# A change to a kernel

A Trainium2 kernel in raw Bass. Each change is traced through the code before it is run; then its result is given, and at the end why.

## The inputs

From the reference program:

~~~python
kernel_name = 'mk_flamingo_gated_d1_seqx_r4_9f9e9b'
~~~

The reference program's inputs, by name, type and shape:

~~~text
x: float32 [4, 1024, 256]
ctx_1024: float32 [4, 154, 256]
g_xattn: float32 [1]
g_ffn: float32 [1]
L0_xattn_Wq: float32 [256, 256]
L0_xattn_bq: float32 [256]
L0_xattn_Wk: float32 [256, 256]
L0_xattn_bk: float32 [256]
L0_xattn_Wv: float32 [256, 256]
L0_xattn_bv: float32 [256]
L0_xattn_Wo: float32 [256, 256]
L0_xattn_bo: float32 [256]
L0_ffn_W1: float32 [256, 1024]
L0_ffn_b1: float32 [1024]
L0_ffn_A1: float32 [3, 256, 8]
L0_ffn_B1: float32 [3, 8, 1024]
L0_ffn_R1: float32 [256, 3]
L0_ffn_W2: float32 [1024, 256]
L0_ffn_b2: float32 [256]
L0_ffn_A2: float32 [3, 1024, 8]
L0_ffn_B2: float32 [3, 8, 256]
L0_ffn_R2: float32 [1024, 3]
~~~

## The kernel

This version passes the check below. Parts that the changes do not touch are left out, as marked.

~~~python
from contextlib import ExitStack
import numpy as np
import concourse.bass as bass
from concourse import mybir
F32 = mybir.dt.float32
F32R = mybir.dt.float32r
ACT = mybir.ActivationFunctionType
ALU = mybir.AluOpType
AX = mybir.AxisListType
B, T, E, S, H = 4, 1024, 256, 154, 16
D = E // H
HID, NE, R = 1024, 3, 8
P = 128
CH = 512
UB = T // CH
TT = CH // P
FT = E // P
HT = HID // P
NG = H // 2
NQ = H // 4
SR = S - P
ZC = 28
NL = NE * R
W2N = E + ZC
HR = 64
KM = 6
LR = 96
EPS = 1e-5
DSEL = 16
class Count:
    def __init__(self, sem, per):
        self.sem, self.per = sem, per
    def at(self, n, k=None):
        return self.per * n + (self.per if k is None else k)
def build(nc, x, ctx_in, wq, wkv, wo, w1, w2, a1, lora, tables, turns, out):
    with ExitStack() as stack:
        def sb(name, shape, dt=F32):
            return stack.enter_context(nc.sbuf_tensor(name, shape, dt))
        def count(name, per):
            return Count(stack.enter_context(nc.semaphore(name)), per)
# ... lines 41 to 49 left out
        o_t = heads_t[:, :, :, :].rearrange("p (f g) c r -> p f g (c r)", g=2)
        qT = sb("qT", [P, NG, CH], F32R)
        max_t = sb("max_t", [P, TT, 2, H // 2], F32R)
        max_f = split[0:H // 2, NQ * 512:].rearrange("p (f t) -> p f t", f=2)
# ... lines 54 to 72 left out
        ks = sb("ks", [P, 2, NG, P], F32R)
        zero = sb("zero", [2 * NG, CH], F32R)
        ctx_sb, k_rc, k_ev, k_rs = x_ln[:, 0:2, :], x_ln[:, 0:2, :], x_ln[:, 2:4, :], xn[:, 0:2, :]
        ctxT = sb("ctxT", [P, FT, S])
        tab = sb("tab", [P, tables.shape[1]])
        turn = sb("turn", [P, UB, 2, CH])
        ident_r = sb("ident_r", [P, P], F32R)
        ln_s = sb("ln_s", [P, 2, TT, 6])
        ln_m = sb("ln_m", [P, 2, TT, 2])
# ... lines 82 to 100 left out
        def cols(n):
            nonlocal o
            o += n
            return tab[:, o - n:o]
# ... lines 105 to 108 left out
        psX = stack.enter_context(nc.psum_tensor("psX", [P, 4, CH], F32))
        psF = stack.enter_context(nc.psum_tensor("psF", [P, 3, CH], F32))
        psO = stack.enter_context(nc.psum_tensor("psO", [P, CH], F32))
        def pv_bank(g):
            return psF[:, g // 2, :] if g % 2 else psO[:, :]
        def hidden_bank(d, m):
            if d is LAST:
                return (psX[:, 0, :], psX[:, 1, :], psF[:, 0, :], psF[:, 1, :],
                        psF[:, 2, :], psX[:, 2, :], psX[:, 3, :], psX[:, 0, :])[m]
            return psX[:, 2, :] if m == 1 else psF[:, m % 3 if m else 1, :]
        def out_bank(d, k):
            if d is LAST:
                return (psX[:, 1, :], psF[:, 0, :], psF[:, 1, :], psF[:, 2, :])[k]
            if d is LAST - 1 and k == 3:
                return psX[:, 2, :]
            return psF[:, F_OF_K[k], :]
        x_loaded = count("x_loaded", 16)
        x1_loaded = [count(f"x1_loaded{u}", 16) for u in range(2)]
        ctx_loaded = count("ctx_loaded", 32)
        tab_loaded = count("tab_loaded", 16)
        wkv_loaded = count("wkv_loaded", 16)
        w_loaded = {n: count(f"{n}_loaded", 16) for n in ("wq", "wo", "w1", "w2a", "w2b", "lora1", "lora2")}
        a1_loaded = count("a1_loaded", 16)
        w_hi = {n: count(f"{n}_hi", 1) for n in w_loaded}
        w_lo = {n: count(f"{n}_lo", 1) for n in w_loaded}
        const_p = count("const_p", 1)
        const_v = count("const_v", 1)
        gate_ready = count("gate_ready", 1)
        gbo_ready = count("gbo_ready", 1)
        ln1_stat, ln1_agg = count("ln1_stat", TT), count("ln1_agg", TT)
        ln1_eps, ln1_rstd, ln1_out = count("ln1_eps", 1), count("ln1_rstd", 2), count("ln1_out", TT)
        ln2_stat, ln2_agg = count("ln2_stat", TT), count("ln2_agg", TT)
        ln2_eps, ln2_rstd = count("ln2_eps", 1), count("ln2_rstd", 2)
        ln2_out_a, ln2_out_v = count("ln2_out_a", TT // 2), count("ln2_out_v", TT // 2)
        xb_ready = count("xb_ready", 1)
        xT_ps, xT_lo_s = count("xT_ps", FT), count("xT_lo_s", FT)
        xT_hi_a, xT_hi_v = count("xT_hi_a", 1), count("xT_hi_v", 1)
        x2T_ps, x2T_hi_s, x2T_lo_s = count("x2T_ps", FT), count("x2T_hi_s", FT), count("x2T_lo_s", FT)
        q_ps, q_prod, q_rot = count("q_ps", 2), count("q_prod", 4), count("q_rot", 2)
        q_hi, q_lo, q_rows = count("q_hi", 2), count("q_lo", 2), count("q_rows", 112)
        turn_loaded = count("turn_loaded", 16)
        max_ps, max_red = count("max_ps", TT * NG // 2), count("max_red", TT * NG // 2)
        maxT_ps = count("maxT_ps", 2)
        maxT_s, max_rows = ([count(f"{n}{f}", per) for f in range(2)] for n, per in (("maxT_s", 1), ("max_rows", 32)))
        sc_ps, sc_exp = count("sc_ps", 10), count("sc_exp", 10)
        pv_ps, pv_t = count("pv_ps", NQ), count("pv_t", NQ)
        den_inv, o_norm = count("den_inv", 2), count("o_norm", 2)
        o_back, o_hi, o_lo = count("o_back", 2), count("o_hi", 2), count("o_lo", 2)
        wo_ps, x1_s = count("wo_ps", 2), count("x1_s", 2)
        z1_ps, g1_v, g1_e = count("z1_ps", 1), count("g1_v", 9), count("g1_e", 1)
        z1T_ps, z1T_s = count("z1T_ps", 1), count("z1T_s", 1)
        w1_ps, w1_hi_s = count("w1_ps", HT), count("h_hi_s", HT)
        w1_lo_v, w1_lo_p, w1_f = (count(n, len(POOLED)) for n in ("h_lo_v", "h_lo_p", "h_f"))
        w2_ps = count("w2_ps", TT)
        g2_c, g2_v, g2_e = count("g2_c", TT), count("g2_v", 16), count("g2_e", 2)
        z2T_ps, z2T_s = count("z2T_ps", 2), count("z2T_s", 2)
        y_ps, y_out, stored = count("y_ps", TT), count("y_out", TT), count("stored", 16)
        ctxT_ps, ctxT_s = count("ctxT_ps", 1), count("ctxT_s", 1)
        k_ps, k_evac = count("k_ps", 1), count("k_evac", 2)
        v_ps, v_evac = count("v_ps", 1), count("v_evac", 5)
        k_rot, k_split = count("k_rot", 4), count("k_split", 2)
        km_ps, km_v, km_a = count("km_ps", 3), count("km_v", 4), count("km_a", 5)
        x_d = x.rearrange("b (u p k) e -> b u p k e", u=UB, k=TT)
        out_d = out.rearrange("b (u p k) e -> b u p k e", u=UB, k=TT)
        q6, q7 = probs[:, 6, :], probs[:, 7, :]
        flat_h = heads_t[:, :, :, :].rearrange("p a b c -> p (a b c)")
        x1_0, x1_1 = (x1[:, u, :, :].rearrange("p k e -> p (k e)") for u in range(UB))
        n_w2 = (HT - 1) * W2N
        staged = {"wq": q6, "wo": x1_1[:, 0:2 * E], "w1": flat_h, "w2a": flat_h[:, 0:n_w2],
                  "w2b": q6[:, 0:W2N], "lora1": x1_0[0:LR, :], "lora2": q7[0:LR, 256:256 + E]}
        ident_0 = q7[:, 128:256]
        ctx_0 = probs_r[:, 3, :].rearrange("p (a e) -> p a e", a=2)
        halves = {n: [t[:, :, :].rearrange("p a b -> p (a b)") for t in pair] for n, pair in
                  {"w1": (w1_hi, w1_lo), "wo": (wo_hi, wo_lo), "w2": (w2_hi, w2_lo),
                   "wq": (wq_hi, wq_lo)}.items()}
        halves["w2a"], halves["w2b"] = ([t[:, 0:n_w2] for t in halves["w2"]], [t[:, n_w2:] for t in halves["w2"]])
        halves["lora1"], halves["lora2"] = ([t, t[64:LR, :]] for t in (lora_sb[:, 0:HID], lora_sb[:, HID:HID + E]))
        def low_args(n):
            hi, lo = halves[n]
            if n in ("lora1", "lora2"):
                return dict(out=lo, in0=staged[n][64:LR, :], in1=hi[64:LR, :].bitcast(F32), op=ALU.subtract)
            return dict(out=lo, in0=staged[n], in1=hi.bitcast(F32), op=ALU.subtract)
        def q_dst(t, s):
            return qT[2 * t + s::8, :, :].bitcast(F32)
        h_f = heads_t[:, :, :, :].rearrange("p a b c -> p a (b c)")
        block = stack.enter_context(nc.Block())
        @block.sync
        def _(sp):
            sp.dma_start(x_ln[:, :, :], x_d[0, 0]).then_inc(x_loaded.sem, 16)
            def stage(n, src):
                sp.dma_start(staged[n], src).then_inc(w_loaded[n].sem, 16)
            stage("wq", wq)
            sp.dma_start(turn[:, 0], turns[0]).then_inc(turn_loaded.sem, 16)
            sp.dma_start(tab[:, :], tables).then_inc(tab_loaded.sem, 16)
            sp.dma_start(ctx_0[:, 0, :], ctx_in[0, 0:P]).then_inc(ctx_loaded.sem, 16)
            sp.dma_start(ctx_0[0:SR, 1, :], ctx_in[0, P:S]).then_inc(ctx_loaded.sem, 16)
            stage("w1", w1)
            sp.dma_start(wkv_sb[:, :, :], wkv.rearrange("(f p) n -> p f n", p=P)).then_inc(wkv_loaded.sem, 16)
            stage("wo", wo)
            sp.dma_start(a1_sb[:, :, :], a1.rearrange("p (f z) -> p f z", f=FT)).then_inc(a1_loaded.sem, 16)
            stage("lora1", lora[:, 0:HID])
            stage("lora2", lora[:, HID:HID + E])
            def rows_of_queries(c):
                for s in range(2):
                    sp.wait_ge(q_hi.sem, q_hi.at(c, s + 1))
                    sp.dma_start(q_dst(0, s), probs[:, 4 + s, :]).then_inc(q_rows.sem, 16)
                sp.dma_start(qT[KM::HR, :, :].bitcast(F32), zero[:, :].bitcast(F32)).then_inc(q_rows.sem, 16)
                for s in range(2):
                    sp.wait_ge(q_lo.sem, q_lo.at(c, s + 1))
                    sp.dma_start(q_dst(1, s), probs[:, s, :]).then_inc(q_rows.sem, 16)
            def rows_of_maxima(c):
                for f in range(2):
                    sp.wait_ge(maxT_s[f].sem, maxT_s[f].at(c))
                    for hh in range(2):
                        sp.dma_start(qT[HR * hh + KM:HR * hh + KM + 1, 4 * f:4 * f + 4, :].bitcast(F32),
                                     max_f[4 * hh:4 * hh + 4, f, :].bitcast(F32)).then_inc(max_rows[f].sem, 16)
            sp.wait_ge(const_v.sem, 1)
            rows_of_queries(0)
            sp.wait_ge(w_lo["w1"].sem, 1)
            stage("w2a", w2[:, 0:n_w2])
            sp.wait_ge(w_lo["wq"].sem, 1)
            stage("w2b", w2[:, n_w2:n_w2 + W2N])
            sp.dma_start(turn[:, 1], turns[1]).then_inc(turn_loaded.sem, 16)
            rows_of_maxima(0)
            for c in range(1, B * UB):
                rows_of_queries(c)
                rows_of_maxima(c)
        @block.gpsimd
        def _(pool):
            nc.gpsimd.memset(ident_0, 0.0).then_inc(const_p.sem, 1)
            pool.wait_ge(const_p.sem, 1)
            nc.gpsimd.affine_select(out=ident_0, in_=ident_0, compare_op=ALU.not_equal, fill=1.0,
                                    base=0, pattern=[[-1, P]], channel_multiplier=1).then_inc(const_p.sem, 1)
            nc.gpsimd.memset(half[:, :], -0.5).then_inc(const_p.sem, 1)
            nc.gpsimd.memset(eps[:, :], EPS)
            nc.gpsimd.memset(zs[:, :, :].bitcast(F32), 0.0).then_inc(const_p.sem, 1)
            pool.wait_ge(const_p.sem, 4)
            nc.gpsimd.memset(zs[:, :, NL:NL + 1].bitcast(F32), 1.0)
            nc.gpsimd.memset(zs[:, :, 64 + NL:65 + NL].bitcast(F32), 1.0).then_inc(const_p.sem, 1)
            def rstd(which, agg, eps_s, out_s, c):
                pool.wait_ge(agg.sem, agg.at(c))
                nc.gpsimd.tensor_tensor(ln_v[:, which, :], ln_m[:, which, :, 1], eps[:, :], ALU.add)
                nc.gpsimd.tensor_scalar(ln_n[:, which, :], ln_m[:, which, :, 0], -1.0, None,
                                        ALU.mult).then_inc(eps_s.sem, 1)
                pool.wait_ge(eps_s.sem, eps_s.at(c))
                nc.gpsimd.tensor_tensor(ln_r[:, which, :], ln_v[:, which, :], half[:, :],
                                        ALU.pow).then_inc(out_s.sem, 1)
                pool.wait_ge(out_s.sem, out_s.at(c, 1))
                nc.gpsimd.tensor_tensor(ln_b[:, which, :], ln_n[:, which, :], ln_r[:, which, :],
                                        ALU.mult).then_inc(out_s.sem, 1)
            def low_blocks(d):
                for i, m in enumerate(POOLED):
                    pool.wait_ge(w1_f.sem, w1_f.at(d, i + 1))
                    nc.gpsimd.tensor_tensor(h_lo[:, m, :], h_f[:, i, :], h_hi[:, m, :].bitcast(F32),
                                            ALU.subtract).then_inc(w1_lo_p.sem, 1)
            def residual_base(b, u):
                pool.wait_ge(x1_loaded[u].sem, x1_loaded[u].at(b))
                for k in range(TT):
                    ins = nc.gpsimd.tensor_tensor(x1[:, u, k], x1[:, u, k], bo_b, ALU.add)
                ins.then_inc(xb_ready.sem, 1)
            def stage_low(n):
                pool.wait_ge(w_hi[n].sem, 1)
                nc.gpsimd.tensor_tensor(**low_args(n)).then_inc(w_lo[n].sem, 1)
            def step(b, u, first=False, last=False):
                c = 2 * b + u
                if not first:
                    rstd(1, ln2_agg, ln2_eps, ln2_rstd, c - 1)
                if first:
                    for n in ("wo", "lora1", "lora2"):
                        stage_low(n)
                        pool.wait_ge(w_lo[n].sem, 1)
                if not last:
                    rstd(0, ln1_agg, ln1_eps, ln1_rstd, c + 1)
                if first:
                    stage_low("w2a")
                    stage_low("w2b")
                else:
                    low_blocks(c - 1)
                residual_base(b, u)
            rstd(0, ln1_agg, ln1_eps, ln1_rstd, 0)
            stage_low("w1")
            pool.wait_ge(gbo_ready.sem, 1)
            step(0, 0, first=True)
            step(0, 1)
            for b in range(1, B - 1):
                step(b, 0)
                step(b, 1)
            step(B - 1, 0)
            step(B - 1, 1, last=True)
            rstd(1, ln2_agg, ln2_eps, ln2_rstd, 2 * B - 1)
        @block.scalar
        def _(act):
            def copy(out_ap, in_ap, **kw):
                return nc.scalar.activation(out_ap, in_ap, ACT.Copy, **kw)
            def stage_high(n):
                act.wait_ge(w_loaded[n].sem, 16)
                copy(halves[n][0], staged[n]).then_inc(w_hi[n].sem, 1)
            def heads_high(c, f2):
                act.wait_ge(o_back.sem, o_back.at(c, f2 + 1))
                copy(oT_hi[:, f2, :], o_t[:, f2, 1, :]).then_inc(o_hi.sem, 1)
            def store(b, u, e):
                act.wait_ge(y_out.sem, y_out.at(e))
                act.dma_start(out_d[b, u], x1[:, u]).then_inc(stored.sem, 16)
            def load(b, u, c):
                act.wait_ge(ln1_out.sem, ln1_out.at(c - 1))
                if u:
                    act.wait_ge(k_split.sem, k_split.at(b))
                act.dma_start(x_ln[:, :, :], x_d[b, u]).then_inc(x_loaded.sem, 16)
            def reload(b, u, c, full):
                if full:
                    act.wait_ge(stored.sem, stored.at(c - 2))
                else:
                    n = "wo" if u else "lora1"
                    act.wait_ge(w_lo[n].sem, 1)
                act.dma_start(x1[:, u], x_d[b, u]).then_inc(x1_loaded[u].sem, 16)
            def load_ctx(b, c):
                act.wait_ge(ln1_out.sem, ln1_out.at(c + 1))
                act.dma_start(ctx_sb[:, 0, :], ctx_in[b, 0:P]).then_inc(ctx_loaded.sem, 16)
                act.dma_start(ctx_sb[0:SR, 1, :], ctx_in[b, P:S]).then_inc(ctx_loaded.sem, 16)
            def xT_high(c):
                act.wait_ge(xT_ps.sem, xT_ps.at(c, 1))
                copy(xT_hi[:, 0, :], psF[:, 1, :]).then_inc(xT_hi_a.sem, 1)
            def x2T_high(d, bank=2):
                for f in range(FT):
                    act.wait_ge(x2T_ps.sem, x2T_ps.at(d, f + 1))
                    copy(xT_hi[:, f, :], psX[:, bank + f, :]).then_inc(x2T_hi_s.sem, 1)
            def ctx_copy(b):
                act.wait_ge(ctxT_ps.sem, ctxT_ps.at(b))
                copy(ctxT[:, :, :], psF[:, CTX_BANK[b > 0], 0:2 * S].rearrange("p (f s) -> p f s", f=FT)).then_inc(ctxT_s.sem, 1)
            def normalise(which, src, c, rstd, done, free, tiles=range(TT)):
                act.wait_ge(rstd.sem, rstd.at(c))
                if free is not None:
                    act.wait_ge(free[0].sem, free[0].at(free[1]))
                for k in tiles:
                    nc.scalar.activation(xn[:, k, :], src[:, k, :], ACT.Identity, bias=ln_b[:, which, k:k + 1],
                                         scale=ln_r[:, which, k:k + 1]).then_inc(done.sem, 1)
            def key_operands(b):
                act.wait_ge(km_ps.sem, km_ps.at(b, 2))
                for hh in range(2):
                    copy(km[:, 4:8, hh, 0:P], psX[:, 3, :].rearrange("p (g s) -> p g s", g=4),
                         scale=mask[:, hh:hh + 1]).then_inc(km_a.sem, 1)
                act.wait_ge(km_ps.sem, km_ps.at(b, 3))
                rest = psO[:, 0:NG * 32].rearrange("p (g s) -> p g s", g=NG)[:, :, 0:SR]
                diagonal = kr[:, :, :].rearrange("p r (c z) -> p r c z", z=P + 32)
                halves_r = rest.rearrange("p (r c) s -> p r c s", r=2)
                copy(diagonal[0:HR, :, :, 0:SR], halves_r[0:HR]).then_inc(km_a.sem, 1)
                copy(diagonal[HR:P, :, 0:2, HR:HR + SR], halves_r[HR:P, :, 0:2]).then_inc(km_a.sem, 1)
                copy(kr[HR:P, :, 2 * P:2 * P + 320].rearrange("p r (c z) -> p r c z", z=P + 32)[:, :, :, 0:SR],
                     halves_r[HR:P, :, 2:4]).then_inc(km_a.sem, 1)
            def q_high(c, first):
                if not first:
                    act.wait_ge(pv_ps.sem, pv_ps.at(c - 1))
                for s in range(2):
                    act.wait_ge(q_rot.sem, q_rot.at(c, s + 1))
                    copy(qh[:, s, :], q_c[:, s, :]).then_inc(q_hi.sem, 1)
                for s in range(2):
                    act.wait_ge(q_hi.sem, q_hi.at(c, s + 1))
                    act.dma_start(q_dst(2, s), probs[:, 4 + s, :]).then_inc(q_rows.sem, 16)
            def relu(d, m):
                act.wait_ge(w1_ps.sem, w1_ps.at(d, m + 1))
                nc.scalar.activation(h_hi[:, m, :], hidden_bank(d, m), ACT.Relu).then_inc(w1_hi_s.sem, 1)
                if m in POOLED and d is not LAST:
                    i = POOLED.index(m)
                    if i == 0:
                        act.wait_ge(o_lo.sem, o_lo.at(d))
                    nc.scalar.activation(h_f[:, i, :], hidden_bank(d, m), ACT.Relu).then_inc(w1_f.sem, 1)
            def maxima_copy(c):
                act.wait_ge(maxT_ps.sem, maxT_ps.at(c, 1))
                copy(max_f[:, 0, :], psO[0:H // 2, :], scale=-1.0).then_inc(maxT_s[0].sem, 1)
            def gate2_exp(e, pr):
                act.wait_ge(g2_v.sem, g2_v.at(e, 8 * pr + 2))
                nc.scalar.activation(zex[:, 2 * pr:2 * pr + 2], zsh[:, 2 * pr:2 * pr + 2],
                                     ACT.Exp).then_inc(g2_e.sem, 1)
            def gate2_copy(e, pr):
                act.wait_ge(z2T_ps.sem, z2T_ps.at(e, pr + 1))
                copy(zT[:, 256 * pr:256 * pr + 256], psO[0:LR, 0:256]).then_inc(z2T_s.sem, 1)
            def gate1_exp(d):
                act.wait_ge(g1_v.sem, g1_v.at(d, 3))
                nc.scalar.activation(zex[:, :, :], zsh[:, :, :], ACT.Exp).then_inc(g1_e.sem, 1)
            def gate1_copy(d):
                act.wait_ge(z1T_ps.sem, z1T_ps.at(d))
                copy(zT[:, :], psO[0:LR, :]).then_inc(z1T_s.sem, 1)
            def step(b, u, first=False, second=False, last=False):
                c = 2 * b + u
                d, e = c - 1, c - 2
                full = not first and not second
                if full and not last:
                    load(b + u, 1 - u, c + 1)
                if second:
                    heads_high(d, 1)
                q_high(c, first)
                if first:
                    load(0, 1, 1)
                elif not second:
                    heads_high(d, 1)
                if u == 0:
                    key_operands(b)
# ... lines 406 to 416 left out
                if not first:
                    gate1_exp(d)
                    gate1_copy(d)
                    for m in range(HT):
                        relu(d, m)
                        if m == 3:
                            maxima_copy(c)
                            if full:
                                store(b - 1, u, e)
                        if m == 5 and not last:
                            normalise(0, x_ln, c + 1, ln1_rstd, ln1_out, (x2T_ps, d))
                else:
# ... lines 429 to 432 left out
                reload(b, u, c, full)
                if u == 1 and not last:
                    load_ctx(b + 1, c)
                if first:
                    for n in ("w2b", "lora2"):
                        act.wait_ge(w_lo[n].sem, 1)
                for i, (kind, n) in enumerate(SCORE_STEPS):
# ... lines 440 to 446 left out
                    nc.scalar.activation(dst, psX[:, 2 * (i % 2):2 * (i % 2) + 2, :], ACT.Exp).then_inc(sc_exp.sem, 1)
                    if i == 2 and not last:
                        xT_high(c + 1)
                    if i == 4 and not last and u == 1:
                        ctx_copy(b + 1)
                heads_high(c, 0)
# ... lines 453 to 489 left out
        def _(dve):
            V = nc.vector
            def tile_stats(which, src, stat, tiles):
                for k in tiles:
                    V.bn_stats(ln_s[:, which, k, :], src[:, k, :]).then_inc(stat.sem, 1)
            def aggregate(which, c, stat, agg):
                dve.wait_ge(stat.sem, stat.at(c))
                V.memset(pace[:, :], 0.0)
                for k in range(TT):
                    V.bn_aggr(ln_m[:, which, k, :], ln_s[:, which, k, :]).then_inc(agg.sem, 1)
            def ln1_stats(c):
                dve.wait_ge(x_loaded.sem, x_loaded.at(c))
                tile_stats(0, x_ln, ln1_stat, range(TT))
                aggregate(0, c, ln1_stat, ln1_agg)
            def normalise2(d, u):
                dve.wait_ge(ln2_rstd.sem, ln2_rstd.at(d, 1))
                if d is not LAST:
                    dve.wait_ge(xT_ps.sem, xT_ps.at(d + 1))
                for k in (2, 3):
                    V.tensor_scalar(xn[:, k, :], x1[:, u, k, :], ln_m[:, 1, k, 0:1], ln_r[:, 1, k:k + 1],
                                    ALU.subtract, ALU.mult).then_inc(ln2_out_v.sem, 1)
            def gates_shift(v, n, i, K):
                nk = K.stop - K.start
                V.tensor_reduce(zmax[:, K], zc[:, K, NL:NL + NE], AX.X, ALU.max).then_inc(v.sem, 1)
                dve.wait_ge(v.sem, v.at(n, i + 1))
                V.tensor_tensor(zsh[:, K], zc[:, K, NL:NL + NE],
                                zmax[:, K].unsqueeze(2).to_broadcast([P, nk, NE]), ALU.subtract).then_inc(v.sem, 1)
# ... lines 517 to 546 left out
            def xT_split(c):
                dve.wait_ge(xT_ps.sem, xT_ps.at(c))
                V.tensor_copy(xT_hi[:, 1, :], psF[:, 2, :]).then_inc(xT_hi_v.sem, 1)
                for f, hi_s in enumerate((xT_hi_a, xT_hi_v)):
                    dve.wait_ge(hi_s.sem, hi_s.at(c))
                    V.tensor_tensor(xT_lo[:, f, :], psF[:, 1 + f, :], xT_hi[:, f, :].bitcast(F32),
                                    ALU.subtract).then_inc(xT_lo_s.sem, 1)
            def x2T_low(d, bank=2):
                for f in range(FT):
                    dve.wait_ge(x2T_hi_s.sem, x2T_hi_s.at(d, f + 1))
                    V.tensor_tensor(xT_lo[:, f, :], psX[:, bank + f, :], xT_hi[:, f, :].bitcast(F32),
                                    ALU.subtract).then_inc(x2T_lo_s.sem, 1)
            def q_products(c, u):
                dve.wait_ge(turn_loaded.sem, turn_loaded.at(u))
                for s in range(2):
                    dve.wait_ge(q_ps.sem, q_ps.at(c, s + 1))
                    for dst, w in ((q_c, s), (q_s, 1 - s)):
                        V.scalar_tensor_tensor(out=dst[:, w, :], in0=psX[:, s, :], scalar=bq_c[:, s:s + 1],
                                               in1=turn[:, u, w ^ s, :], op0=ALU.add, op1=ALU.mult).then_inc(q_prod.sem, 1)
            def q_turn(c):
                dve.wait_ge(q_prod.sem, q_prod.at(c))
                for s, op in enumerate((ALU.subtract, ALU.add)):
                    V.tensor_tensor(q_c[:, s, :], q_c[:, s, :], q_s[:, s, :], op).then_inc(q_rot.sem, 1)
            def q_low(c, parts=range(2)):
                for s in parts:
                    dve.wait_ge(q_hi.sem, q_hi.at(c, s + 1))
                    V.tensor_tensor(ql[:, s, :], q_c[:, s, :], qh[:, s, :].bitcast(F32), ALU.subtract).then_inc(q_lo.sem, 1)
# ... lines 574 to 583 left out
            def keys_bias(b):
                dve.wait_ge(k_ps.sem, k_ps.at(b))
                V.tensor_tensor(k_ev[:, 0, :], psF[:, 2, 0:E], bk_b, ALU.add).then_inc(k_evac.sem, 1)
                V.tensor_tensor(k_ev[0:SR, 1, :], psF[0:SR, 2, E:2 * E], bk_b[0:SR, :], ALU.add).then_inc(k_evac.sem, 1)
# ... lines 588 to 614 left out
            def h_low(d, m):
                dve.wait_ge(w1_hi_s.sem, w1_hi_s.at(d, m + 1))
                V.scalar_tensor_tensor(out=h_lo[:, m, :], in0=hidden_bank(d, m), scalar=0.0,
                                       in1=h_hi[:, m, :].bitcast(F32), op0=ALU.max,
                                       op1=ALU.subtract).then_inc(w1_lo_v.sem, 1)
            def reduce_max(c, n):
                i = UNITS[n] if c else n
                half, k, j = i // 8, i % 8 // 2, i % 2
                dve.wait_ge(max_ps.sem, max_ps.at(c, n + 1))
                V.tensor_reduce(max_t[:, k, half, :].rearrange("p (h g) -> p g h", h=2)[:, 2 * j:2 * j + 2, :],
                                psX[:, 2 * j:2 * j + 2, 0:2 * S].rearrange("p g (h s) -> p g h s", h=2),
                                AX.X, ALU.max).then_inc(max_red.sem, 1)
            def copy_z2(d, k):
                n = (2, 3, 1, 4)[k] if d is LAST - 1 else (1, 2, 4, 3)[k] if d is LAST else k + 1
                dve.wait_ge(w2_ps.sem, w2_ps.at(d, n))
                z = psX[:, 2, 0:ZC] if d is LAST and k == 3 else out_bank(d, k)[:, E:W2N]
                V.tensor_copy(zc[:, k, 0:ZC], z).then_inc(g2_c.sem, 1)
            def gates2(d, pr):
                dve.wait_ge(g2_c.sem, g2_c.at(d, 3 if d is LAST - 1 and pr == 0 else 2 * pr + 2))
                K = slice(2 * pr, 2 * pr + 2)
                gates_shift(g2_v, d, 8 * pr, K)
                gates_weigh(g2_v, g2_e, d, 8 * pr, K, g2_e.at(d, pr + 1))
            def finish(d, u, k):
                dve.wait_ge(y_ps.sem, y_ps.at(d, k + 1))
                V.scalar_tensor_tensor(out=x1[:, u, k, :], in0=out_bank(d, k)[:, 0:E], scalar=gate[:, 1:2],
                                       in1=x1[:, u, k, :], op0=ALU.mult, op1=ALU.add).then_inc(y_out.sem, 1)
            def head_blocks(c, g):
                dve.wait_ge(pv_ps.sem, pv_ps.at(c, 2 if g < 2 else 4))
                if c:
                    dve.wait_ge(w1_lo_p.sem, w1_lo_p.at(c - 1, g + 1))
                V.transpose(heads_t[:, g, :, :].rearrange("p c r -> p (c r)"), pv_bank(g)).then_inc(pv_t.sem, 1)
# ... lines 646 to 654 left out
            def head_back(c, f2):
                dve.wait_ge(o_norm.sem, o_norm.at(c, f2 + 1))
                V.transpose(o_t[:, f2, 1, :], o_t[:, f2, 0, :]).then_inc(o_back.sem, 1)
            def head_low(c, f2):
                dve.wait_ge(o_hi.sem, o_hi.at(c, f2 + 1))
                V.tensor_tensor(oT_lo[:, f2, :], o_t[:, f2, 1, :], oT_hi[:, f2, :].bitcast(F32),
                                ALU.subtract).then_inc(o_lo.sem, 1)
            def gates1_shift(d):
                dve.wait_ge(z1_ps.sem, z1_ps.at(d))
                z = psX[:, 3, 0:P]
                V.transpose(zc[:, :, :].rearrange("p k z -> p (k z)"), z).then_inc(g1_v.sem, 1)
                dve.wait_ge(g1_v.sem, g1_v.at(d, 1))
                gates_shift(g1_v, d, 1, slice(0, TT))
            def gates1_weigh(d):
                gates_weigh(g1_v, g1_e, d, 1, slice(0, TT), g1_e.at(d))
            def ln2_stats(d, u):
                dve.wait_ge(x1_s.sem, x1_s.at(d))
                tile_stats(1, x1[:, u], ln2_stat, range(TT))
                aggregate(1, d, ln2_stat, ln2_agg)
            def step(b, u, first=False, second=False, last=False):
                c = 2 * b + u
                d, e = c - 1, c - 2
                full = not first and not second
                if first:
                    q_products(c, u)
# ... lines 680 to 715 left out
                if full:
                    copy_z2(e, 2)
                if not last and not first:
                    dve.wait_ge(x_loaded.sem, x_loaded.at(c + 1))
                    tile_stats(0, x_ln, ln1_stat, (0, 1))
                if not first:
                    normalise2(d, 1 - u)
                if not last and not first:
                    tile_stats(0, x_ln, ln1_stat, (2, 3))
                    aggregate(0, c + 1, ln1_stat, ln1_agg)
# ... lines 726 to 730 left out
                if first:
                    for i in range(16):
                        reduce_max(c, i)
                        if i == 5:
                            ln1_stats(c + 1)
                else:
                    gates1_shift(d)
                    if full:
                        finish(e, u, 2)
                    gates1_weigh(d)
                    reduce_max(c, 0)
                    if full:
                        finish(e, u, 3)
                    reduce_max(c, 1)
                    h_low(d, 0)
                    reduce_max(c, 2)
                    h_low(d, 2)
                    for n in range(3, 8):
                        reduce_max(c, n)
                    h_low(d, 4)
                    for n in range(8, 12):
                        reduce_max(c, n)
                    h_low(d, 6)
                    for n in range(12, 16):
                        reduce_max(c, n)
                dve.wait_ge(maxT_ps.sem, maxT_ps.at(c))
                V.tensor_scalar(max_f[:, 1, :], psO[0:H // 2, :], -1.0, None, ALU.mult).then_inc(maxT_s[1].sem, 1)
                if not last:
                    xT_split(c + 1)
                if first:
                    dve.wait_ge(w_lo["w2a"].sem, 1)
                head_blocks(c, 0)
                head_blocks(c, 1)
                head_norm(c, 0)
                head_back(c, 0)
                if u == 1 and not last:
                    keys_bias(b + 1)
                    rotate_keys(b + 1)
                head_low(c, 0)
                if not last:
                    q_products(c + 1, 1 - u)
            V.memset(zero[:, :].bitcast(F32), 0.0)
            V.memset(qT[:, :, :].bitcast(F32), 0.0).then_inc(const_v.sem, 1)
            V.memset(ks[:, :, :, :].bitcast(F32), 0.0).then_inc(const_v.sem, 1)
            V.memset(kr[:, :, :].bitcast(F32), 0.0).then_inc(const_v.sem, 1)
            V.memset(v_sb[:, :, :], 0.0).then_inc(const_v.sem, 1)
            V.memset(vr_sb[:, :, :], 0.0).then_inc(const_v.sem, 1)
            dve.wait_ge(const_p.sem, 5)
            V.tensor_copy(ident_r[:, :], ident_0).then_inc(const_v.sem, 1)
            ln1_stats(0)
            dve.wait_ge(w_hi["wq"].sem, 1)
            V.tensor_tensor(**low_args("wq")).then_inc(w_lo["wq"].sem, 1)
            xT_split(0)
            dve.wait_ge(const_v.sem, 6)
            V.memset(ks[:, :, :, :].rearrange("p a g (h r) -> p (a g h) r", h=2)[:, :, KM:KM + 1].bitcast(F32), 1.0)
            V.memset(v_sb[:, :, DSEL:DSEL + 1], 1.0)
            for j in range(4):
                ins = V.memset(vr_sb[32 * j:32 * j + SR, :, 32 * j + DSEL:32 * j + DSEL + 1], 1.0)
            ins.then_inc(const_v.sem, 1)
            dve.wait_ge(gate_ready.sem, 1)
            V.tensor_scalar(bo_b, bo_b, gate[:, 0:1], None, ALU.mult).then_inc(gbo_ready.sem, 1)
            step(0, 0, first=True)
            step(0, 1, second=True)
            for b in range(1, B - 1):
                step(b, 0)
                step(b, 1)
            step(B - 1, 0)
            step(B - 1, 1, last=True)
            d, e = LAST, LAST - 1
            head_blocks(d, 2)
            head_blocks(d, 3)
            head_norm(d, 1)
            head_back(d, 1)
            head_low(d, 1)
            residual(d, 1)
            ln2_stats(d, 1)
            copy_z2(e, 2)
            copy_z2(e, 0)
            copy_z2(e, 1)
            gates2(e, 0)
            copy_z2(e, 3)
            normalise2(d, 1)
            gates2(e, 1)
            x2T_low(d, 0)
            finish(e, 0, 0)
            finish(e, 0, 1)
            gates1_shift(d)
            finish(e, 0, 2)
            gates1_weigh(d)
            finish(e, 0, 3)
            for m in range(HT):
                h_low(d, m)
            copy_z2(d, 0)
# ... lines 824 to 833 left out
        def _(pe):
            mm = nc.tensor.matmul
            ident = ident_r[:, :].bitcast(F32)
            def tokens(k):
                return slice(P * k, P * k + P)
            def transpose_x(c, banks, src_s, ps):
                pe.wait_ge(src_s.sem, src_s.at(c))
                for f in range(FT):
                    for k in range(TT):
                        ins = nc.tensor.transpose(banks[:, f, tokens(k)], xn[:, k, P * f:P * f + P], ident)
                    ins.then_inc(ps.sem, 1)
            def transpose_x2(d, bank=2):
                for n, k in enumerate((0, 2, 1, 3)):
                    done = ln2_out_v if k >= 2 else ln2_out_a
                    pe.wait_ge(done.sem, done.at(d, k % 2 + 1))
                    for f in range(FT):
                        ins = nc.tensor.transpose(psX[:, bank + f, tokens(k)], xn[:, k, P * f:P * f + P], ident)
                        if n == TT - 1:
                            ins.then_inc(x2T_ps.sem, 1)
            def ctx_transposed(b, src):
                pe.wait_ge(ctx_loaded.sem, ctx_loaded.at(b))
                if src is ctx_sb:
                    pe.wait_ge(xT_lo_s.sem, xT_lo_s.at(2 * b))
                bank = CTX_BANK[b > 0]
                for f in range(FT):
                    nc.tensor.transpose(psF[:, bank, S * f:S * f + P], src[:, 0, P * f:P * f + P], ident)
                    ins = nc.tensor.transpose(psF[:, bank, S * f + P:S * f + S], src[0:SR, 1, P * f:P * f + P],
                                              ident[0:SR, 0:SR])
                ins.then_inc(ctxT_ps.sem, 1)
            def project_q(c, first):
                pe.wait_ge(xT_hi_a.sem, xT_hi_a.at(c))
                pe.wait_ge(xT_hi_v.sem, xT_hi_v.at(c))
                pe.wait_ge(xT_lo_s.sem, xT_lo_s.at(c))
                if first:
                    pe.wait_ge(w_lo["wq"].sem, 1)
                for s in range(2):
                    n = 0
                    for a, w in ((xT_hi, wq_hi), (xT_lo, wq_hi), (xT_hi, wq_lo)):
                        for f in range(FT):
                            ins = mm(psX[:, s, :], w[:, f, P * s:P * s + P], a[:, f, :], start=n == 0, stop=n == 5)
                            n += 1
                    ins.then_inc(q_ps.sem, 1)
# ... lines 876 to 891 left out
            def project_k(b):
                pe.wait_ge(ctxT_s.sem, ctxT_s.at(b))
                for o, n, rows in ((0, P, slice(0, P)), (E, SR, slice(P, S))):
                    for f in range(FT):
                        ins = mm(psF[0:n, 2, o:o + E], ctxT[:, f, rows], wkv_sb[:, f, 0:E], start=f == 0, stop=f == FT - 1)
                ins.then_inc(k_ps.sem, 1)
# ... lines 898 to 922 left out
            def lora1_operand(d):
                pe.wait_ge(g1_v.sem, g1_v.at(d))
                o_ps = psO[0:LR, :].rearrange("r (j k p) -> r k j p", j=4, k=TT)
                for k in range(TT):
                    ins = nc.tensor.transpose(o_ps[:, k].bitcast(F32R), zs[:, k, :], ident_r[:, :])
                ins.then_inc(z1T_ps.sem, 1)
            def block_taken(d, m):
                done = w1_f if m in POOLED else w1_lo_v
                pe.wait_ge(done.sem, done.at(d, m // 2 + 1))
            def lows_done(d):
                pe.wait_ge(w1_lo_v.sem, w1_lo_v.at(d))
                pe.wait_ge(w1_lo_p.sem, w1_lo_p.at(d))
            def hidden_main(d, m, second=False, parts=(0, 1)):
# ... lines 936 to 942 left out
                elif parts[0] == 0:
                    if m >= 4:
                        block_taken(d, m - 3 if m > 4 else 0)
                    elif m != 1 and not second:
                        pe.wait_ge(y_out.sem, y_out.at(d - 1, max(m + 1, 2)))
                ops = [(a, w, f) for a, w in ((xT_hi, w1_hi), (xT_lo, w1_hi), (xT_hi, w1_lo)) for f in range(FT)]
# ... lines 949 to 951 left out
            def hidden_lora(d, m):
                if m == 0:
                    pe.wait_ge(z1T_s.sem, z1T_s.at(d))
                mm(hidden_bank(d, m), lora_sb[:, P * m:P * m + P], zT[:, :], start=False, stop=True).then_inc(w1_ps.sem, 1)
            def key_transposes(b):
                pe.wait_ge(k_split.sem, k_split.at(b))
                for g in range(NG):
                    ins = nc.tensor.transpose(psX[:, 2 + g // 4, tokens(g % 4)].bitcast(F32R), ks[:, 0, g, :], ident_r[:, :])
                    if g % 4 == 3:
                        ins.then_inc(km_ps.sem, 1)
                for g in range(NG):
                    ins = nc.tensor.transpose(psO[:, 32 * g:32 * g + SR].bitcast(F32R), ks[0:SR, 1, g, :],
                                              ident_r[0:SR, 0:SR])
                ins.then_inc(km_ps.sem, 1)
            def max_scores(c, n):
# ... lines 967 to 971 left out
                if before:
                    pe.wait_ge(max_red.sem, max_red.at(c, before[-1] + 1))
                elif j and c:
                    pe.wait_ge(g1_v.sem, g1_v.at(c - 1, 1))
                    block_taken(c - 1, 1)
                for g in range(4 * half + 2 * j, 4 * half + 2 * j + 2):
                    ins = mm(psX[:, g % 4, 0:2 * S].rearrange("p (h s) -> p h s", h=2), qT[:, g, tokens(k)],
                             km[:, g, :, 0:S], start=True, stop=True)
                ins.then_inc(max_ps.sem, 1)
            def out_tile(d, k, m0=0, m1=HT):
                if k == 0 and d is not LAST:
                    pe.wait_ge(w1_hi_s.sem, w1_hi_s.at(d))
                    lows_done(d)
                if k == 3 and m0 == 0 and d is not LAST and d is not LAST - 1:
                    pe.wait_ge(y_out.sem, y_out.at(d, 1))
                cs = slice(0, E if k == 3 and d is LAST else W2N)
                for m in range(m0, m1):
                    if k == 0 and d is LAST:
                        pe.wait_ge(w1_hi_s.sem, w1_hi_s.at(d, m + 1))
                        pe.wait_ge(w1_lo_v.sem, w1_lo_v.at(d, max(m + 1, 2)))
                    for i, (a, w) in enumerate(((h_hi, w2_hi), (h_lo, w2_hi), (h_hi, w2_lo))):
                        ins = mm(out_bank(d, k)[:, cs], a[:, m, tokens(k)], w[:, m, cs],
                                 start=m == 0 and i == 0, stop=m == HT - 1 and i == 2)
                if m1 == HT and not (k == 3 and d is LAST):
                    ins.then_inc(w2_ps.sem, 1)
            def last_routes():
                for m in range(HT):
                    for i, (a, w) in enumerate(((h_hi, w2_hi), (h_lo, w2_hi), (h_hi, w2_lo))):
                        ins = mm(psX[:, 2, 0:ZC], a[:, m, tokens(3)], w[:, m, E:W2N],
                                 start=m == 0 and i == 0, stop=m == HT - 1 and i == 2)
                ins.then_inc(w2_ps.sem, 1)
            def lora2_operand(d, pr):
                pe.wait_ge(g2_v.sem, g2_v.at(d, 8 * pr + 8))
                if pr == 1:
                    pe.wait_ge(z2T_s.sem, z2T_s.at(d, 1))
                for j in range(2):
                    ins = nc.tensor.transpose(psO[0:LR, tokens(j)].bitcast(F32R), zs[:, 2 * pr + j, :], ident_r[:, :])
                ins.then_inc(z2T_ps.sem, 1)
            def out_lora(d, pr):
                pe.wait_ge(z2T_s.sem, z2T_s.at(d, pr + 1))
                for k in (2 * pr, 2 * pr + 1):
                    mm(out_bank(d, k)[:, 0:E], zT[:, tokens(k)], lora_sb[:, HID:HID + E], start=False, stop=True,
                       skip_group_check=True).then_inc(y_ps.sem, 1)
            def max_transposed(c, half, first):
                pe.wait_ge(max_red.sem, max_red.at(c, 8 * half + 8))
                if half:
                    pe.wait_ge(maxT_s[0].sem, maxT_s[0].at(c))
                elif not first:
                    pe.wait_ge(z1T_s.sem, z1T_s.at(c - 1))
                for k in range(TT):
                    ins = nc.tensor.transpose(psO[0:H // 2, tokens(k)].bitcast(F32R), max_t[:, k, half, :], ident_r[:, :])
                ins.then_inc(maxT_ps.sem, 1)
            def scores(c, i):
                if i < 2:
                    pe.wait_ge(max_red.sem, max_red.at(c, 15 + i))
                else:
                    pe.wait_ge(sc_exp.sem, sc_exp.at(c, i - 1))
                if i % 5 == 0:
                    pe.wait_ge(max_rows[i // 5].sem, max_rows[i // 5].at(c))
                kind, n = SCORE_STEPS[i]
                if kind == "rest":
                    for k in range(4):
                        for hh in range(2):
                            rows = slice(HR * hh, HR * hh + HR)
                            ins = mm(psX[:, 2 * (i % 2) + hh, :], kr[rows, n // 2, P * k:P * k + P], qT[rows, 2 * n + k, :],
                                     start=k == 0, stop=k == 3)
                else:
                    for hh in range(2):
                        rows = slice(HR * hh, HR * hh + HR)
                        ins = mm(psX[:, 2 * (i % 2) + hh, :], km[rows, n // 2, hh, 0:P], qT[rows, n // 2, :],
                                 start=True, stop=True)
                ins.then_inc(sc_ps.sem, 1)
            def values_rest(c, g, first, last):
                pe.wait_ge(sc_exp.sem, sc_exp.at(c, (1, 1, 6, 6)[g]))
                if g == 0:
                    pe.wait_ge(maxT_s[1].sem, maxT_s[1].at(c))
                    if first:
                        pe.wait_ge(const_v.sem, 7)
                if g == 2:
                    pe.wait_ge(pv_t.sem, pv_t.at(c, 1))
                if g == 3 and not last:
                    pe.wait_ge(xT_lo_s.sem, xT_lo_s.at(c + 1, 1))
                mm(pv_bank(g), vr_sb[:, g, :], probs_r[:, g, :], start=True, stop=False)
            def values(c, part):
                pe.wait_ge(sc_exp.sem, sc_exp.at(c, (3, 5, 8, 10)[part]))
                for p in (2 * part, 2 * part + 1):
                    for hh in range(2):
                        g, j = 2 * (p // 4) + hh, (p + 2 * hh) % 4
                        ins = mm(pv_bank(g)[32 * j:32 * j + 32, :], v_sb[:, 4 * g + j, :], probs[:, 2 * (p % 4) + hh, :],
                                 start=False, stop=True)
                ins.then_inc(pv_ps.sem, 1)
            def step(b, u, first=False, second=False, last=False):
                c = 2 * b + u
                d, e = c - 1, c - 2
                full = not first and not second
                if first:
                    project_q(c, first)
                    pe.wait_ge(wkv_loaded.sem, 16)
                    project_k(b)
                if u == 0:
                    if first:
                        key_transposes(b)
                        project_v(b)
                    else:
                        project_v(b)
                        pe.wait_ge(pv_t.sem, pv_t.at(d, 3))
                        key_transposes(b)
                if full:
                    pe.wait_ge(pv_t.sem, pv_t.at(d, 2))
                    out_tile(e, 0)
                    pe.wait_ge(pv_t.sem, pv_t.at(d))
                    out_tile(e, 1)
                if not first:
                    project_out(d, c, second)
                if u == 0:
                    pe.wait_ge(v_evac.sem, v_evac.at(b))
                    pe.wait_ge(km_v.sem, km_v.at(b))
# ... lines 1089 to 1133 left out
                scores(c, 0)
                max_transposed(c, 1, first)
                scores(c, 1)
                if last:
                    pe.wait_ge(w1_hi_s.sem, w1_hi_s.at(d))
                    lows_done(d)
                    out_tile(LAST - 1, 2, 0, 3)
                else:
                    if not first:
                        block_taken(d, 6)
                        block_taken(d, 7)
                    transpose_x(c + 1, psF[:, 1:3, :], ln1_out, xT_ps)
                scores(c, 2)
                values_rest(c, 0, first, last)
                scores(c, 3)
                values_rest(c, 1, first, last)
                scores(c, 4)
                values(c, 0)
                if u == 1 and not last:
                    ctx_transposed(b + 1, ctx_sb)
                scores(c, 5)
                scores(c, 6)
                values(c, 1)
                scores(c, 7)
                if u == 1 and not last:
                    project_k(b + 1)
                if last:
                    out_tile(LAST - 1, 2, 3, 5)
                scores(c, 8)
                values_rest(c, 3, first, last)
                scores(c, 9)
                values_rest(c, 2, first, last)
                values(c, 2)
                if last:
                    out_tile(LAST - 1, 2, 5, 8)
                if not last:
                    pe.wait_ge(sc_exp.sem, sc_exp.at(c, 9))
                    project_q(c + 1, False)
                values(c, 3)
            pe.wait_ge(const_v.sem, 6)
            transpose_x(0, psF[:, 1:3, :], ln1_out, xT_ps)
            ctx_transposed(0, ctx_0)
            step(0, 0, first=True)
            step(0, 1, second=True)
            for b in range(1, B - 1):
                step(b, 0)
                step(b, 1)
            step(B - 1, 0)
            step(B - 1, 1, last=True)
            d, e = LAST, LAST - 1
            pe.wait_ge(pv_t.sem, pv_t.at(d, 2))
            out_tile(e, 0)
            pe.wait_ge(pv_t.sem, pv_t.at(d))
            out_tile(e, 1, 0, 3)
            project_out(d, None, False)
            out_tile(e, 1, 3, HT)
            out_tile(e, 3)
            lora2_operand(e, 0)
            pe.wait_ge(x1_s.sem, x1_s.at(d))
            transpose_x2(d, 0)
            out_lora(e, 0)
            lora2_operand(e, 1)
            router1(d)
            out_lora(e, 1)
            for m in range(3):
                hidden_main(d, m)
            lora1_operand(d)
            hidden_main(d, 3)
            for m in range(4, HT):
                hidden_lora(d, m - 4)
                hidden_main(d, m)
            for m in range(4, HT):
                hidden_lora(d, m)
            out_tile(d, 0)
            out_tile(d, 1)
            last_routes()
            lora2_operand(d, 0)
            out_tile(d, 2, 0, HT // 2)
            out_lora(d, 0)
# ... lines 1213 to 1216 left out
SCORE_STEPS = [("rest", 0), ("main", 0), ("main", 2), ("main", 4), ("main", 6),
               ("rest", 2), ("main", 8), ("main", 10), ("main", 12), ("main", 14)]
CTX_BANK = (0, 2)
LAST = B * UB - 1
UNITS_AT = {3: ((2, 3), (4,)), 4: ((5,), (6,)), 5: ((7, 8), (9,)), 6: ((10,), (11,)), 7: ((12,), (13,))}
UNITS = [0, 2, 1, 4, 3, 6, 5, 7, 8, 9, 10, 11, 12, 13, 14, 15]
POOLED = (1, 3, 5, 7)
QT_ACT = [0, 1, 2, 3, 4, 6]
F_OF_K = [0, 1, 2, 0]
# ... lines 1226 to 1229 left out
    def cs(pos, down):
        pos = pos.astype(f)
        scale = (base[None, :] ** (pos[:, None] / f(E))).astype(f)
        if down:
            scale = (f(1.0) / scale).astype(f)
        ang = pos[:, None] * inv[None, :]
        c, s = np.cos(ang).astype(f) * scale, np.sin(ang).astype(f) * scale
        return np.concatenate([c, c], 1), np.concatenate([-s, s], 1)
# ... lines 1238 to 1247 left out
def kernel(**inputs):
# ... lines 1249 to 1260 left out
    def lora_router(a, r):
        n = a.shape[1]
        return _np.concatenate([a.transpose(1, 0, 2).reshape(n, NL), r, _np.zeros((n, 1), r.dtype)], 1)
# ... lines 1264 to 1283 left out
    args = [nc.dram_tensor(n, a.shape, mybir.dt.from_np(a.dtype), kind="ExternalInput").ap()
            for n, a in arrays.items()]
    args.append(nc.dram_tensor("out_0_dram", (B, T, E), F32, kind="ExternalOutput").ap())
# ... lines 1287 to 1290 left out
~~~

## The check

Each version is built for the chip and then run in the instruction-level simulator with its race detector on. The run must end, and the outputs must be finite and agree with the reference within bounds. A version can fail by a data race, a semaphore race, a deadlock, NaN or inf, wrong values, a read of memory that it has not written, or a refusal by the build. The simulator fills memory that was never written with NaN and refuses most reads of bytes that still belong to an earlier tile.

## Change 1, to the kernel above

~~~diff
--- before.py
+++ after.py
@@ -145,6 +145,7 @@
         xT_hi_a, xT_hi_v = count("xT_hi_a", 1), count("xT_hi_v", 1)
         x2T_ps, x2T_hi_s, x2T_lo_s = count("x2T_ps", FT), count("x2T_hi_s", FT), count("x2T_lo_s", FT)
         q_ps, q_prod, q_rot = count("q_ps", 2), count("q_prod", 4), count("q_rot", 2)
+        q_zero = count("q_zero", 1)
         q_hi, q_lo, q_rows = count("q_hi", 2), count("q_lo", 2), count("q_rows", 112)
         turn_loaded = count("turn_loaded", 16)
         max_ps, max_red = count("max_ps", TT * NG // 2), count("max_red", TT * NG // 2)
@@ -222,7 +223,7 @@
                     for hh in range(2):
                         sp.dma_start(qT[HR * hh + KM:HR * hh + KM + 1, 4 * f:4 * f + 4, :].bitcast(F32),
                                      max_f[4 * hh:4 * hh + 4, f, :].bitcast(F32)).then_inc(max_rows[f].sem, 16)
-            sp.wait_ge(const_v.sem, 1)
+            sp.wait_ge(q_zero.sem, 1)
             rows_of_queries(0)
             sp.wait_ge(w_lo["w1"].sem, 1)
             stage("w2a", w2[:, 0:n_w2])
@@ -286,6 +287,8 @@
                     low_blocks(c - 1)
                 residual_base(b, u)
             rstd(0, ln1_agg, ln1_eps, ln1_rstd, 0)
+            nc.gpsimd.memset(zero[:, :].bitcast(F32), 0.0)
+            nc.gpsimd.memset(qT[:, :, :].bitcast(F32), 0.0).then_inc(q_zero.sem, 1)
             stage_low("w1")
             pool.wait_ge(gbo_ready.sem, 1)
             step(0, 0, first=True)
@@ -769,19 +772,17 @@
                 head_low(c, 0)
                 if not last:
                     q_products(c + 1, 1 - u)
-            V.memset(zero[:, :].bitcast(F32), 0.0)
-            V.memset(qT[:, :, :].bitcast(F32), 0.0).then_inc(const_v.sem, 1)
+            dve.wait_ge(const_p.sem, 5)
+            V.tensor_copy(ident_r[:, :], ident_0).then_inc(const_v.sem, 1)
+            ln1_stats(0)
             V.memset(ks[:, :, :, :].bitcast(F32), 0.0).then_inc(const_v.sem, 1)
             V.memset(kr[:, :, :].bitcast(F32), 0.0).then_inc(const_v.sem, 1)
             V.memset(v_sb[:, :, :], 0.0).then_inc(const_v.sem, 1)
             V.memset(vr_sb[:, :, :], 0.0).then_inc(const_v.sem, 1)
-            dve.wait_ge(const_p.sem, 5)
-            V.tensor_copy(ident_r[:, :], ident_0).then_inc(const_v.sem, 1)
-            ln1_stats(0)
             dve.wait_ge(w_hi["wq"].sem, 1)
             V.tensor_tensor(**low_args("wq")).then_inc(w_lo["wq"].sem, 1)
             xT_split(0)
-            dve.wait_ge(const_v.sem, 6)
+            dve.wait_ge(const_v.sem, 5)
             V.memset(ks[:, :, :, :].rearrange("p a g (h r) -> p (a g h) r", h=2)[:, :, KM:KM + 1].bitcast(F32), 1.0)
             V.memset(v_sb[:, :, DSEL:DSEL + 1], 1.0)
             for j in range(4):
@@ -1046,7 +1047,7 @@
                 if g == 0:
                     pe.wait_ge(maxT_s[1].sem, maxT_s[1].at(c))
                     if first:
-                        pe.wait_ge(const_v.sem, 7)
+                        pe.wait_ge(const_v.sem, 6)
                 if g == 2:
                     pe.wait_ge(pv_t.sem, pv_t.at(c, 1))
                 if g == 3 and not last:
@@ -1170,7 +1171,7 @@
                     pe.wait_ge(sc_exp.sem, sc_exp.at(c, 9))
                     project_q(c + 1, False)
                 values(c, 3)
-            pe.wait_ge(const_v.sem, 6)
+            pe.wait_ge(const_v.sem, 1)
             transpose_x(0, psF[:, 1:3, :], ln1_out, xT_ps)
             ctx_transposed(0, ctx_0)
             step(0, 0, first=True)
~~~

### Trace

1. The hunks, in order.
- Hunk 1 adds the semaphore `q_zero`, 1 per use.
- Hunk 2 makes SP wait on `q_zero` >= 1 instead of `const_v` >= 1 before `rows_of_queries(0)`.
- Hunk 3 moves the zero fills of `zero` [16, 512] and `qT` [128, 8, 512] to GpSimd, after `rstd(0, ..., 0)` and before `stage_low("w1")`. The `qT` fill increments `q_zero`.
- Hunk 4 moves the `ident_r` copy and `ln1_stats(0)` to the front of the DVE stream, drops the two fills there, and lowers the DVE wait from 6 to 5.
- Hunk 5 lowers `values_rest` from `const_v` 7 to 6.
- Hunk 6 lowers the first PE wait from 6 to 1.

2. Count of `const_v`. The old increments were qT 1, ks 2, kr 3, v_sb 4, vr_sb 5, ident_r 6, and the ones in vr_sb 7. The new ones are ident_r 1, ks 2, kr 3, v_sb 4, vr_sb 5, ones 6. The DVE wait of 5 covers all four fills before the ones are written over ks, v_sb and vr_sb. The `values_rest` wait of 6 covers the ones. The PE wait of 1 is met by the ident_r copy, which is the first increment. All increments come from one in-order engine, so each threshold names one instruction. The printed counts are consistent.

3. Does PE now run ahead of a fill that it used to wait for? `transpose_x(0)` reads xn and ident_r, and `ctx_transposed(0, ctx_0)` reads ctx_0 and ident. Neither touches ks, kr, v_sb or vr_sb. `key_transposes(0)` reads ks after `pe.wait_ge(k_split.sem, k_split.at(b))`. `rotate_keys` is left out, but `k_split` must be raised by work that consumes `keys_bias`, and the printed DVE stream passes `dve.wait_ge(const_v.sem, 5)` before step(0, 0). ks is therefore filled first.

4. kr is written by ScalarE in `key_operands(0)` after `km_ps.at(b, 3)`. PE raises that after `k_split`, which comes from DVE after its wait for 5. The chain kr fill, `const_v` 5, `k_split`, `km_ps`, ScalarE copy holds. v_sb is read after `sc_exp` and vr_sb after `const_v` 6. Its values are written by `values_bias` (left out), and PE waits `v_evac.at(b)`. No gap is printed here.

5. The front of the DVE stream: `dve.wait_ge(const_p.sem, 5)`. GpSimd increments `const_p` on the identity fill, affine_select, half, zs and the zs ones, which makes 5, with waits only on its own counts. DVE then copies ident_0, runs `ln1_stats(0)` on x_loaded, and releases `rstd(0, ..., 0)`. GpSimd reaches the new fills after that. No cycle forms: SP waits for `q_zero`, and its earlier loads (x, wq, turn, tab, ctx and w1 among them) are already issued.

6. Legality of the new GpSimd fills. Both destinations are SBUF tensors, at partitions 0-15 and 0-127, as fp32 through bitcast, the same form as the zs fills. The `zero` fill has no increment, but the following `qT` fill does. Can a Q7 core still be writing `zero` when `q_zero` rises? The Trainium skill's GPSIMD Engine Reference says an instruction completes when all eight cores have drained, and each core starts N+1 only after finishing its share of N. Completion of the qT fill thus implies each core finished its share of `zero`. This closes.

7. Who else writes qT after the fill? SP's DMAs in `rows_of_queries(0)` go to `q_dst(0, s)`, `qT[KM::HR]` and `q_dst(1, s)`, all after `sp.wait_ge(q_zero.sem, 1)`. `rows_of_maxima(0)` follows on the same sequencer. These are ordered.

8. ScalarE also writes qT. `q_high(0, True)` ends with
`act.wait_ge(q_hi.sem, q_hi.at(c, s + 1))` and
`act.dma_start(q_dst(2, s), probs[:, 4 + s, :])`.
For s = 0, `q_dst(2, 0)` is `qT[4::8]`, partitions 4, 12, ..., 124; for s = 1 it is 5, 13, ..., 125. The new fill covers all of these. What orders it before these DMAs?

9. The chain backward. `q_hi` (1, 2) comes from ScalarE's copies after `q_rot` (1, 2). `q_rot` comes from DVE after `q_prod` 4, and `q_products(0, 0)` waits `turn_loaded` 16 and `q_ps` 1, 2. The first turn DMA is issued by SP before its `q_zero` wait. `q_ps` comes from `project_q(0)`, which waits `xT_hi_a`, `xT_hi_v`, `xT_lo_s` and `w_lo["wq"]`. `w_lo["wq"]` is DVE work. The xT counts lead to `xT_ps`, then `ln1_out`, then `ln1_rstd.at(0)` = 2, which GpSimd raises in `rstd` before the new fill. `const_p` 5 is earlier still.

10. Other entries into the chain. DVE waits `gate_ready` before step(0, 0). The ScalarE prologue is left out, so its exact waits cannot be quoted. The diff adds no `q_zero` wait there. GpSimd's increments after the fill begin with `w_lo["w1"]`, then `w_lo["wo"]` after `gbo_ready`. A ScalarE wait for w2a before `q_high` is excluded, because SP stages it after `rows_of_queries(0)`, which needs `q_hi`. No printed wait ahead of `q_high(0)` uses `w_lo["w1"]`.

11. In the earlier version the fill was on DVE, and DVE's `const_v` 6 wait preceded `q_rot`, so `q_hi` carried the order to ScalarE's DMA. The move to GpSimd breaks that carrier. SP's wait protects SP's own DMAs, but not ScalarE's on the first trip; the SP and ScalarE sequencers are independent streams.

12. If the fill lands late, rows 4 and 5 of each group of eight would be zeroed and scores would be wrong. In likely timing the fill starts right after `rstd` and takes a few microseconds, while the DMA follows normalise, transposes, split, twelve matmuls and the rotation. Values would thus probably be right, while the pair stays unordered. Later trips, c >= 1, pass `pv_ps.at(c - 1)` first, and PE's scores depend on qT rows from SP after `q_zero`; they are ordered.

13. Weighing. Counts, the identity path, kr, ks and the absence of deadlock hold. The one fault is on the first trip: GpSimd's `qT` fill against ScalarE's DMAs into `q_dst(2, s)`, two writes to the same SBUF bytes with no printed wait between them. The race detector is expected to report a data race. The remaining doubt is an unseen ScalarE prologue wait on a later GpSimd count.

Verdict before the run: it fails with a data race (chance of passing: 17 in 100).

### Result

The version failed with a data race.

~~~text
RaceCondition: Single-core race (core 0)
WRITE(qT) without proper synchronization with prior op WRITE(qT) which is Pool instruction #18, but this WRITE is only synchronized with Pool instructions through #16. The current op is SDMA packets on HWDGE queue of Activation (qActDynamicHW) engines 0,1,2,3,4,5,6,7,8,9,10,11,12,13,14,15 (#0 on engine 0).
Prior Instruction I-211 :  PL Memset out=[dt.float32@qT_set:[[4096, 128], [1, 4096]]] mode=Const constant=0  update:S[q_zero]++1
Current Instruction I-451 : ACT DMACopy wait:S[q_hi]>=1 out=[dt.float32@qT_set+16384:[[32768, 16], [512, 8], [1, 512]]] in=[dt.float32@probs_set+2048:[[4096, 128], [1, 1], [1, 512]]] queue=qActDynamicHW mode=Copy oob_is_err=True cce_op=AluOpType.bypass single_packet=False ant_dge_precooked=False  update:S[q_rows]+=16
~~~

## Trying a fix

Steps 8 and 11 found this: ACT DMACopy I-451 writes `q_dst(2, 0)` behind `q_hi` >= 1, ordered only through Pool #16, while the `qT` Memset I-211 is Pool #18. ScalarE needs its own `q_zero` wait; placed before the loop, it also covers `q_dst(2, 1)`.

~~~diff
--- before.py
+++ after.py
@@ -365,4 +365,6 @@
                     act.wait_ge(q_rot.sem, q_rot.at(c, s + 1))
                     copy(qh[:, s, :], q_c[:, s, :]).then_inc(q_hi.sem, 1)
+                if first:
+                    act.wait_ge(q_zero.sem, q_zero.at(0))
                 for s in range(2):
                     act.wait_ge(q_hi.sem, q_hi.at(c, s + 1))
~~~

`q_zero.at(0)` is 1, raised by the `qT` fill itself, so both ScalarE DMAs of the first trip follow the fill; later trips follow in the same stream. The fill depends only on `rstd` for trip 0, which needs nothing from `q_high`, so no cycle forms. The former PE wait on four DVE fills is still carried by `k_split`. A fault in left-out lines remains possible, but a pass is the likelier result. Chance of passing: 90 in 100.

The patched version passed the check.

The run confirms that the wait cures the race. The patched version was not run on a chip. The change stays whole, and the `qh` copies of the first trip may still overlap the fill; both DMAs have to follow it anyway. The forecast's "still carried by `k_split`" rests on the left-out `rotate_keys`. The run shows no fault there, but tests no hunk alone.

## Why change 1 failed

The deciding rule is from the Trainium skill's architecture page: engines run independently and order only through semaphores. A wait on SP's stream therefore orders a ScalarE DMA only if ScalarE waits, directly or through other semaphores, on something that SP raises after it, and the first trip's DMAs have no such wait.

Before the change, the DVE wait on `const_v` made the rotation, and so ScalarE's DMAs, follow the fill.

On a chip nothing orders the pair either, and a late fill would zero query rows. The long chain makes that unlikely in time (not run).

The trace in hindsight. The forecast of the trace was right: the version failed with a data race on the pair that it named. Steps 8, 9 and 11 decided it, and they hold. Step 10 left a doubt over the left-out ScalarE prologue; the message settles it, since the DMA is synchronised with Pool only up to an instruction before the fill. Steps 3 and 4 leaned on the unseen `rotate_keys` and `values_bias`; the pass of the patched version shows no fault there in the simulator. The timing estimate in step 12 stays not run.

To carry over. When a fill moves to another engine under a new semaphore, list every queue that later writes or reads the buffer, DMA issuers included, and check that each one's waits lead back to the completion of the fill, directly or through other semaphores; a wait on one DMA queue does not by itself cover another.
